# Pacing of the embedding-row gathers on the GpSimd queue, and the spacing of the transpose turns that consume them

A Trainium2 kernel in raw Bass, reviewed for correctness before it was run.

## The reference

~~~python
import numpy as np
import jax
import jax.numpy as jnp
def _softmax(x, axis=-1):
    return jax.nn.softmax(x, axis=axis)
def _gelu(x):
    return jax.nn.gelu(x, approximate=True)
def _silu(x):
    return jax.nn.silu(x)
def _sigmoid(x):
    return jax.nn.sigmoid(x)
def _layernorm(x, axis=-1, eps=1e-05):
    m = jnp.mean(x, axis=axis, keepdims=True)
    v = jnp.var(x, axis=axis, keepdims=True)
    return (x - m) / jnp.sqrt(v + eps)
def _scatter_add(tgt, idx, src, axis=0):
    return tgt.at[idx].add(src)
def _segment_sum(src, seg, n):
    return jax.ops.segment_sum(src, seg, n)
kernel_name = 'mk_dlrm_tower_d1_rec_r8_851d7a'
def setup_inputs(seed: int=0):
    np.random.seed(seed)
    _w = jnp.asarray
    def _rec_inputs():
        import jax
        import jax.numpy as jnp
        _tk = jax.random.key(seed)
        dense_ctx = jax.random.normal(jax.random.fold_in(_tk, 190), (2048, 16), jnp.float32)
        ids = jnp.stack([jax.random.randint(jax.random.fold_in(_tk, 200 + f), (2048,), 0, v, jnp.int32) for f, v in enumerate([1000, 12500, 1250, 1250, 125000, 12500, 12500, 1000, 125000, 12500, 1000, 1000, 1000, 125000, 1000, 1250, 1250, 12500, 1000, 1250, 1000, 1000, 1250, 12500, 1250, 12500, 12500, 1000, 1250, 1000, 1000, 1000, 1000, 1000, 1000, 1000, 1000, 1000, 1000, 1000])], axis=1)
        tbl_0 = 0.05 * jax.random.normal(jax.random.fold_in(_tk, 500 + 0), (1000, 64), jnp.float32)
        tbl_1 = 0.05 * jax.random.normal(jax.random.fold_in(_tk, 500 + 1), (12500, 64), jnp.float32)
        tbl_2 = 0.05 * jax.random.normal(jax.random.fold_in(_tk, 500 + 2), (1250, 64), jnp.float32)
        tbl_3 = 0.05 * jax.random.normal(jax.random.fold_in(_tk, 500 + 3), (1250, 64), jnp.float32)
        tbl_4 = 0.05 * jax.random.normal(jax.random.fold_in(_tk, 500 + 4), (125000, 64), jnp.float32)
        tbl_5 = 0.05 * jax.random.normal(jax.random.fold_in(_tk, 500 + 5), (12500, 64), jnp.float32)
        tbl_6 = 0.05 * jax.random.normal(jax.random.fold_in(_tk, 500 + 6), (12500, 64), jnp.float32)
        tbl_7 = 0.05 * jax.random.normal(jax.random.fold_in(_tk, 500 + 7), (1000, 64), jnp.float32)
        tbl_8 = 0.05 * jax.random.normal(jax.random.fold_in(_tk, 500 + 8), (125000, 64), jnp.float32)
        tbl_9 = 0.05 * jax.random.normal(jax.random.fold_in(_tk, 500 + 9), (12500, 64), jnp.float32)
        tbl_10 = 0.05 * jax.random.normal(jax.random.fold_in(_tk, 500 + 10), (1000, 64), jnp.float32)
        tbl_11 = 0.05 * jax.random.normal(jax.random.fold_in(_tk, 500 + 11), (1000, 64), jnp.float32)
        tbl_12 = 0.05 * jax.random.normal(jax.random.fold_in(_tk, 500 + 12), (1000, 64), jnp.float32)
        tbl_13 = 0.05 * jax.random.normal(jax.random.fold_in(_tk, 500 + 13), (125000, 64), jnp.float32)
        tbl_14 = 0.05 * jax.random.normal(jax.random.fold_in(_tk, 500 + 14), (1000, 64), jnp.float32)
        tbl_15 = 0.05 * jax.random.normal(jax.random.fold_in(_tk, 500 + 15), (1250, 64), jnp.float32)
        tbl_16 = 0.05 * jax.random.normal(jax.random.fold_in(_tk, 500 + 16), (1250, 64), jnp.float32)
        tbl_17 = 0.05 * jax.random.normal(jax.random.fold_in(_tk, 500 + 17), (12500, 64), jnp.float32)
        tbl_18 = 0.05 * jax.random.normal(jax.random.fold_in(_tk, 500 + 18), (1000, 64), jnp.float32)
        tbl_19 = 0.05 * jax.random.normal(jax.random.fold_in(_tk, 500 + 19), (1250, 64), jnp.float32)
        tbl_20 = 0.05 * jax.random.normal(jax.random.fold_in(_tk, 500 + 20), (1000, 64), jnp.float32)
        tbl_21 = 0.05 * jax.random.normal(jax.random.fold_in(_tk, 500 + 21), (1000, 64), jnp.float32)
        tbl_22 = 0.05 * jax.random.normal(jax.random.fold_in(_tk, 500 + 22), (1250, 64), jnp.float32)
        tbl_23 = 0.05 * jax.random.normal(jax.random.fold_in(_tk, 500 + 23), (12500, 64), jnp.float32)
        tbl_24 = 0.05 * jax.random.normal(jax.random.fold_in(_tk, 500 + 24), (1250, 64), jnp.float32)
        tbl_25 = 0.05 * jax.random.normal(jax.random.fold_in(_tk, 500 + 25), (12500, 64), jnp.float32)
        tbl_26 = 0.05 * jax.random.normal(jax.random.fold_in(_tk, 500 + 26), (12500, 64), jnp.float32)
        tbl_27 = 0.05 * jax.random.normal(jax.random.fold_in(_tk, 500 + 27), (1000, 64), jnp.float32)
        tbl_28 = 0.05 * jax.random.normal(jax.random.fold_in(_tk, 500 + 28), (1250, 64), jnp.float32)
        tbl_29 = 0.05 * jax.random.normal(jax.random.fold_in(_tk, 500 + 29), (1000, 64), jnp.float32)
        tbl_30 = 0.05 * jax.random.normal(jax.random.fold_in(_tk, 500 + 30), (1000, 64), jnp.float32)
        tbl_31 = 0.05 * jax.random.normal(jax.random.fold_in(_tk, 500 + 31), (1000, 64), jnp.float32)
        tbl_32 = 0.05 * jax.random.normal(jax.random.fold_in(_tk, 500 + 32), (1000, 64), jnp.float32)
        tbl_33 = 0.05 * jax.random.normal(jax.random.fold_in(_tk, 500 + 33), (1000, 64), jnp.float32)
        tbl_34 = 0.05 * jax.random.normal(jax.random.fold_in(_tk, 500 + 34), (1000, 64), jnp.float32)
        tbl_35 = 0.05 * jax.random.normal(jax.random.fold_in(_tk, 500 + 35), (1000, 64), jnp.float32)
        tbl_36 = 0.05 * jax.random.normal(jax.random.fold_in(_tk, 500 + 36), (1000, 64), jnp.float32)
        tbl_37 = 0.05 * jax.random.normal(jax.random.fold_in(_tk, 500 + 37), (1000, 64), jnp.float32)
        tbl_38 = 0.05 * jax.random.normal(jax.random.fold_in(_tk, 500 + 38), (1000, 64), jnp.float32)
        tbl_39 = 0.05 * jax.random.normal(jax.random.fold_in(_tk, 500 + 39), (1000, 64), jnp.float32)
        _rk = jax.random.fold_in(_tk, 7)
        W_top1 = 0.0354441 * jax.random.normal(jax.random.fold_in(_tk, 801), (796, 512), jnp.float32)
        W_top2 = 0.0441942 * jax.random.normal(jax.random.fold_in(_tk, 802), (512, 256), jnp.float32)
        W_top3 = 0.0625 * jax.random.normal(jax.random.fold_in(_tk, 803), (256, 1), jnp.float32)
        b_top1 = jnp.zeros((512,), jnp.float32)
        b_top2 = jnp.zeros((256,), jnp.float32)
        return (dense_ctx, ids, tbl_0, tbl_1, tbl_2, tbl_3, tbl_4, tbl_5, tbl_6, tbl_7, tbl_8, tbl_9, tbl_10, tbl_11, tbl_12, tbl_13, tbl_14, tbl_15, tbl_16, tbl_17, tbl_18, tbl_19, tbl_20, tbl_21, tbl_22, tbl_23, tbl_24, tbl_25, tbl_26, tbl_27, tbl_28, tbl_29, tbl_30, tbl_31, tbl_32, tbl_33, tbl_34, tbl_35, tbl_36, tbl_37, tbl_38, tbl_39, W_top1, b_top1, W_top2, b_top2, W_top3)
    dense_ctx, ids, tbl_0, tbl_1, tbl_2, tbl_3, tbl_4, tbl_5, tbl_6, tbl_7, tbl_8, tbl_9, tbl_10, tbl_11, tbl_12, tbl_13, tbl_14, tbl_15, tbl_16, tbl_17, tbl_18, tbl_19, tbl_20, tbl_21, tbl_22, tbl_23, tbl_24, tbl_25, tbl_26, tbl_27, tbl_28, tbl_29, tbl_30, tbl_31, tbl_32, tbl_33, tbl_34, tbl_35, tbl_36, tbl_37, tbl_38, tbl_39, W_top1, b_top1, W_top2, b_top2, W_top3 = _rec_inputs()
    def _L0_rec_setup():
        import jax, jax.numpy as jnp
        import numpy as np
        B, N, E = (1024, 40, 64)
        P = N * (N - 1) // 2
        def _pair_indices(n):
            row, col = ([], [])
            for i in range(n - 1):
                for j in range(i + 1, n):
                    row.append(i)
                    col.append(j)
            return (np.asarray(row), np.asarray(col))
        key = jax.random.key(seed)
        k1, k2 = jax.random.split(key)
        inputs = jax.random.normal(k1, (B, N, E), dtype=jnp.float32)
        std = float(np.sqrt(2.0 / (E + E)))
        param = jax.random.normal(k2, (E, P, E), dtype=jnp.float32) * std
        return {'inputs': inputs, 'param': param}
    _L0_rec_all = _L0_rec_setup()
    _L0_rec_in = {k: v for k, v in _L0_rec_all.items() if k in ('param',)}
    del _L0_rec_all
    return {'dense_ctx': dense_ctx, 'ids': ids, 'tbl_0': tbl_0, 'tbl_1': tbl_1, 'tbl_2': tbl_2, 'tbl_3': tbl_3, 'tbl_4': tbl_4, 'tbl_5': tbl_5, 'tbl_6': tbl_6, 'tbl_7': tbl_7, 'tbl_8': tbl_8, 'tbl_9': tbl_9, 'tbl_10': tbl_10, 'tbl_11': tbl_11, 'tbl_12': tbl_12, 'tbl_13': tbl_13, 'tbl_14': tbl_14, 'tbl_15': tbl_15, 'tbl_16': tbl_16, 'tbl_17': tbl_17, 'tbl_18': tbl_18, 'tbl_19': tbl_19, 'tbl_20': tbl_20, 'tbl_21': tbl_21, 'tbl_22': tbl_22, 'tbl_23': tbl_23, 'tbl_24': tbl_24, 'tbl_25': tbl_25, 'tbl_26': tbl_26, 'tbl_27': tbl_27, 'tbl_28': tbl_28, 'tbl_29': tbl_29, 'tbl_30': tbl_30, 'tbl_31': tbl_31, 'tbl_32': tbl_32, 'tbl_33': tbl_33, 'tbl_34': tbl_34, 'tbl_35': tbl_35, 'tbl_36': tbl_36, 'tbl_37': tbl_37, 'tbl_38': tbl_38, 'tbl_39': tbl_39, 'W_top1': W_top1, 'b_top1': b_top1, 'W_top2': W_top2, 'b_top2': b_top2, 'W_top3': W_top3, 'L0_rec_param': _L0_rec_in['param']}
def reference(dense_ctx, ids, tbl_0, tbl_1, tbl_2, tbl_3, tbl_4, tbl_5, tbl_6, tbl_7, tbl_8, tbl_9, tbl_10, tbl_11, tbl_12, tbl_13, tbl_14, tbl_15, tbl_16, tbl_17, tbl_18, tbl_19, tbl_20, tbl_21, tbl_22, tbl_23, tbl_24, tbl_25, tbl_26, tbl_27, tbl_28, tbl_29, tbl_30, tbl_31, tbl_32, tbl_33, tbl_34, tbl_35, tbl_36, tbl_37, tbl_38, tbl_39, W_top1, b_top1, W_top2, b_top2, W_top3, L0_rec_param):
    import jax
    import jax.numpy as jnp
    def _L0_rec_ref(inputs, param):
        import jax, jax.numpy as jnp
        import numpy as np
        B, N, E = (1024, 40, 64)
        P = N * (N - 1) // 2
        def _pair_indices(n):
            row, col = ([], [])
            for i in range(n - 1):
                for j in range(i + 1, n):
                    row.append(i)
                    col.append(j)
            return (np.asarray(row), np.asarray(col))
        n = inputs.shape[1]
        rowidx, colidx = _pair_indices(n)
        p = inputs[:, rowidx]
        q = inputs[:, colidx]
        out = jnp.einsum('bie,fie,bif->bi', p, param, q)
        return out[:, None, :]
    e = jnp.stack([tbl_0[ids[:, 0]], tbl_1[ids[:, 1]], tbl_2[ids[:, 2]], tbl_3[ids[:, 3]], tbl_4[ids[:, 4]], tbl_5[ids[:, 5]], tbl_6[ids[:, 6]], tbl_7[ids[:, 7]], tbl_8[ids[:, 8]], tbl_9[ids[:, 9]], tbl_10[ids[:, 10]], tbl_11[ids[:, 11]], tbl_12[ids[:, 12]], tbl_13[ids[:, 13]], tbl_14[ids[:, 14]], tbl_15[ids[:, 15]], tbl_16[ids[:, 16]], tbl_17[ids[:, 17]], tbl_18[ids[:, 18]], tbl_19[ids[:, 19]], tbl_20[ids[:, 20]], tbl_21[ids[:, 21]], tbl_22[ids[:, 22]], tbl_23[ids[:, 23]], tbl_24[ids[:, 24]], tbl_25[ids[:, 25]], tbl_26[ids[:, 26]], tbl_27[ids[:, 27]], tbl_28[ids[:, 28]], tbl_29[ids[:, 29]], tbl_30[ids[:, 30]], tbl_31[ids[:, 31]], tbl_32[ids[:, 32]], tbl_33[ids[:, 33]], tbl_34[ids[:, 34]], tbl_35[ids[:, 35]], tbl_36[ids[:, 36]], tbl_37[ids[:, 37]], tbl_38[ids[:, 38]], tbl_39[ids[:, 39]]], axis=1)
    z = _L0_rec_ref(e, L0_rec_param)
    z = z.reshape(z.shape[0], -1)
    h = jnp.concatenate([z, dense_ctx], axis=1)
    h = jnp.maximum(h @ W_top1 + b_top1, 0.0)
    h = jnp.maximum(h @ W_top2 + b_top2, 0.0)
    y = h @ W_top3
    return y
_drawn_inputs = setup_inputs
def setup_inputs(seed=0):
    import zlib
    import numpy as np
    out = dict(_drawn_inputs(seed))
    spreads = {'b_top1': (0.0, 0.1), 'b_top2': (0.0, 0.1)}
    factors = {}
    for name, (base, spread) in spreads.items():
        noise = np.random.default_rng([zlib.crc32(name.encode()), seed]).standard_normal(out[name].shape)
        drawn = base * np.exp(spread * noise) if base else spread * noise
        out[name] = jnp.asarray(drawn.astype(out[name].dtype))
    for name, factor in factors.items():
        out[name] = (out[name] * factor).astype(out[name].dtype)
    return out
~~~

## The kernel before

This version passed the check below.

~~~python
from contextlib import ExitStack
from itertools import product
import concourse.bass as bass
import numpy as np
from concourse import mybir
F32 = mybir.dt.float32
I32 = mybir.dt.int32
ALU = mybir.AluOpType
ACT = mybir.ActivationFunctionType
P = 128
FIELDS = 40
E = 64
B = 2048
CH = 512
NCH = B // CH
BT = CH // P
DENSE = 16
H1, H2 = 512, 256
DUOS = FIELDS // 2
UNITS = []
FIRST = {}
for _m in range(1, DUOS):
    FIRST[_m] = len(UNITS)
    UNITS += [("full", _m, _k) for _k in range(_m)]
    if _m % 2:
        UNITS.append(("diag", _m - 1, _m))
FIRST[0] = 0
NU = len(UNITS)
BATCH = 4
NB = NU // BATCH
QUADS = BATCH // 2
SLOTS = 16
NG = -(-NB * QUADS // SLOTS)
GROUP_BATCHES = SLOTS // QUADS
DENSE_ROW = 2 * (NB * QUADS - (NG - 1) * SLOTS)
assert NU == 200 and NB * BATCH == NU and DENSE_ROW + DENSE <= 32
RING = 3
PROD = 4 * BATCH
RAW = 6
STAGE = 6
TURN = 9
FLIGHT = 4
FIRST_TURN = 12
AUX_AT = {}
_at = 0
for _c in range(NCH):
    for _d in range(DUOS):
        _at += TURN
        if _c >= 2:
            _at = max(_at, NU * (_c - 1) + FIRST_TURN)
        _at = min(_at, NU * _c + FIRST[_d])
        AUX_AT.setdefault(_at, []).append(("duo", _c, _d))
for _c in range(NCH - 1):
    for _n, _at in enumerate((13, 21, 29, 37)):
        AUX_AT.setdefault(NU * (_c + 1) + _at, []).append(("h1", _c, _n))
    for _n, _at in enumerate((46, 51)):
        AUX_AT.setdefault(NU * (_c + 1) + _at, []).append(("h2", _c, _n))
    AUX_AT.setdefault(NU * (_c + 1) + 57, []).append(("y", _c, 0))
AUX = [x for at in sorted(AUX_AT) for x in AUX_AT[at]]
AUX_NO = {x: n for n, x in enumerate(AUX)}
def pair_index(r, c):
    return r * (2 * FIELDS - 1 - r) // 2 + c - r - 1
def fm_mlp_kernel(nc, dense_t, ids_t, tables, param_b, W1g, b1t, W2t, b2t, W3t, out):
    out_v = out.rearrange("(a n) o -> a (n o)", n=CH)
    with ExitStack() as ctx:
        def sb(name, shape, dt=F32):
            return ctx.enter_context(nc.sbuf_tensor(name, shape, dt))
        def sem(name):
            return ctx.enter_context(nc.semaphore(name))
        ident = sb("ident", [P, P])
        sel = sb("sel", [P, 62])
        idx = sb("idx", [P, NCH, FIELDS, BT], I32)
        stage = sb("stage", [P, STAGE, BT, 2 * E])
        emb = sb("emb", [P, 2, DUOS, CH])
        raw = sb("raw", [P, RAW, BATCH * P])
        prod = sb("prod", [P, PROD, CH])
        z = sb("z", [P, 2, NG, CH])
        W1 = sb("W1", [P, NG, H1])
        W2 = sb("W2", [P, H1 // P, H2])
        W3 = sb("W3", [P, H2 // P])
        b1 = sb("b1", [P, H1 // P])
        b2 = sb("b2", [P, H2 // P])
        h1 = sb("h1", [P, H1 // P, CH])
        h2 = sb("h2", [P, H2 // P, CH])
        y_out = sb("y_out", [1, CH])
        ring = ctx.enter_context(nc.psum_tensor("ring", [P, RING, 2, CH], F32))
        z_ps = ctx.enter_context(nc.psum_tensor("z_ps", [P, CH], F32))
        aux = ctx.enter_context(nc.psum_tensor("aux", [P, CH], F32))
        first_idx_loaded = sem("first_idx_loaded")
        idx_loaded = sem("idx_loaded")
        consts_loaded = sem("consts_loaded")
        consts_made = sem("consts_made")
        ident_zero = sem("ident_zero")
        sel_zero = sem("sel_zero")
        pool_waited = sem("pool_waited")
        gathered = [sem(f"gathered{i}") for i in range(STAGE)]
        raw_loaded = [sem(f"raw_loaded{i}") for i in range(RAW)]
        unit_ready = sem("unit_ready")
        prod_done = sem("prod_done")
        batch_summed = sem("batch_summed")
        z_saved = sem("z_saved")
        dense_loaded = sem("dense_loaded")
        aux_ready = sem("aux_ready")
        aux_saved = sem("aux_saved")
        tail_ready = sem("tail_ready")
        tail_saved = sem("tail_saved")
        stored = sem("stored")
        block = ctx.enter_context(nc.Block())
        @block.sync
        def _(sp):
            def load_weights(n):
                if n >= RAW:
                    sp.wait_ge(unit_ready, BATCH * (n - RAW + 1))
                sp.dma_start(raw[:, n % RAW, :], param_b[n % NB]).then_inc(raw_loaded[n % RAW], 16)
            sp.dma_start(idx[:, 0, :, :], ids_t[:, 0, :, :]).then_inc(first_idx_loaded, 16)
            for n in range(3):
                load_weights(n)
            sp.dma_start(idx[:, 1:, :, :], ids_t[:, 1:, :, :]).then_inc(idx_loaded, 16)
            for n in range(3, RAW):
                load_weights(n)
            sp.dma_start(b1[:], b1t).then_inc(consts_loaded, 16)
            sp.dma_start(b2[:], b2t).then_inc(consts_loaded, 16)
            sp.dma_start(W3[:], W3t).then_inc(consts_loaded, 16)
            sp.dma_start(W1[:], W1g).then_inc(consts_loaded, 16)
            sp.dma_start(W2[:], W2t).then_inc(consts_loaded, 16)
            for n in range(RAW, NCH * NB):
                load_weights(n)
                if n >= NB and n % NB == RAW:
                    c = n // NB - 1
                    sp.wait_ge(z_saved, NG * (c + 1))
                    sp.dma_start(
                        z[DENSE_ROW : DENSE_ROW + DENSE, c % 2, NG - 1, :], dense_t[:, CH * c : CH * c + CH]
                    ).then_inc(dense_loaded, 16)
            sp.wait_ge(z_saved, NG * NCH)
            sp.dma_start(
                z[DENSE_ROW : DENSE_ROW + DENSE, (NCH - 1) % 2, NG - 1, :], dense_t[:, CH * (NCH - 1) : B]
            ).then_inc(dense_loaded, 16)
        @block.gpsimd
        def _(pool):
            pool.memset(ident[:], 0.0).then_inc(ident_zero, 1)
            pool.wait_ge(ident_zero, 1)
            pool.affine_select(
                out=ident[:], in_=ident[:], compare_op=ALU.not_equal, fill=1.0, base=0, pattern=[[-1, P]],
                channel_multiplier=1,
            ).then_inc(consts_made, 1)
            pool.wait_ge(first_idx_loaded, 16)
            pool.sem_inc(pool_waited, 1)
            for n in range(NCH * DUOS):
                c, d = divmod(n, DUOS)
                if n == DUOS:
                    pool.wait_ge(idx_loaded, 16)
                if n >= STAGE:
                    before = divmod(n - STAGE, DUOS)
                    pool.wait_ge(aux_ready, AUX_NO["duo", before[0], before[1]] + 1)
                    pool.sem_inc(pool_waited, 1)
                for i, (f, t) in enumerate(product((2 * d, 2 * d + 1), range(BT))):
                    if i % FLIGHT == 0 and (n or i):
                        at = n if i else n - 1
                        pool.wait_ge(gathered[at % STAGE], 16 * (2 * BT * (at // STAGE) + (i or 2 * BT)))
                        pool.sem_inc(pool_waited, 1)
                    pool.indirect_dma_start(
                        stage[:, n % STAGE, t, E * (f % 2) : E * (f % 2) + E], None, tables[f],
                        bass.IndirectOffsetOnAxis(ap=idx[:, c, f, t : t + 1], axis=0),
                    ).then_inc(gathered[n % STAGE], 16)
        @block.scalar
        def _(act):
            def save_aux(kind, c, n):
                act.wait_ge(aux_ready, AUX_NO[kind, c, n] + 1)
                if kind == "duo":
                    if c >= 2:
                        act.wait_ge(prod_done, NU * (c - 1))
                    act.activation(emb[:, c % 2, n, :], aux[:], ACT.Copy).then_inc(aux_saved, 1)
                elif kind == "h1":
                    if (c, n) == (0, 0):
                        act.wait_ge(consts_loaded, 16 * 5)
                    act.activation(h1[:, n, :], aux[:], ACT.Relu, bias=b1[:, n : n + 1]).then_inc(aux_saved, 1)
                elif kind == "h2":
                    act.activation(h2[:, n, :], aux[:], ACT.Relu, bias=b2[:, n : n + 1]).then_inc(aux_saved, 1)
                else:
                    if c:
                        act.wait_ge(stored, 16 * c)
                    act.activation(y_out[:], aux[0:1, :], ACT.Copy).then_inc(aux_saved, 1)
                    act.wait_ge(aux_saved, AUX_NO[kind, c, n] + 1)
                    act.dma_start(out_v[c : c + 1, :], y_out[:]).then_inc(stored, 16)
            def save_z(c, b):
                if b % GROUP_BATCHES == GROUP_BATCHES - 1 or b == NB - 1:
                    act.wait_ge(batch_summed, NB * c + b + 1)
                    act.activation(z[:, c % 2, b // GROUP_BATCHES, :], z_ps[:], ACT.Copy).then_inc(z_saved, 1)
            for u in range(NCH * NU):
                for kind, c, n in AUX_AT.get(u, ()):
                    save_aux(kind, c, n)
                if u % BATCH == BATCH - 1 and u >= BATCH:
                    c, b = divmod(u // BATCH - 1, NB)
                    save_z(c, b)
            save_z(NCH - 1, NB - 1)
            for m in range(H1 // P):
                act.wait_ge(tail_ready, m + 1)
                act.activation(
                    h1[:, m, :], ring[:, m - 1, 0, :] if m else aux[:], ACT.Relu, bias=b1[:, m : m + 1]
                ).then_inc(tail_saved, 1)
            for m in range(H2 // P):
                act.wait_ge(tail_ready, H1 // P + m + 1)
                act.activation(h2[:, m, :], ring[:, m, 1, :], ACT.Relu, bias=b2[:, m : m + 1]).then_inc(tail_saved, 1)
            act.wait_ge(tail_ready, H1 // P + H2 // P + 1)
            act.wait_ge(stored, 16 * (NCH - 1))
            act.activation(y_out[:], ring[0:1, 2, 1, :], ACT.Copy).then_inc(tail_saved, 1)
            act.wait_ge(tail_saved, H1 // P + H2 // P + 1)
            act.dma_start(out_v[NCH - 1 : NCH, :], y_out[:]).then_inc(stored, 16)
            act.wait_ge(stored, 16 * NCH)
        @block.vector
        def _(dve):
            dve.memset(sel[:], 0.0).then_inc(sel_zero, 1)
            dve.wait_ge(sel_zero, 1)
            dve.memset(sel[0:E, 30:31], 1.0).then_inc(consts_made, 1)
            dve.memset(sel[E:P, 31:32], 1.0).then_inc(consts_made, 1)
            for n in range(NCH * NU):
                c, u = divmod(n, NU)
                kind, m, k = UNITS[u]
                dve.wait_ge(unit_ready, n + 1)
                if n % BATCH == 0 and n >= 2 * BATCH:
                    dve.wait_ge(batch_summed, n // BATCH - 1)
                if kind == "full":
                    by = emb[:, c % 2, k : k + 1, :].to_broadcast([P, 2, CH])
                else:
                    by = emb[:, c % 2, m : m + 2, :]
                slot = 2 * n % PROD
                dve.tensor_tensor(prod[:, slot : slot + 2, :], ring[:, n % RING, :, :], by, ALU.mult).then_inc(
                    prod_done, 1
                )
        @block.tensor
        def _(pe):
            pe.wait_ge(consts_made, 3)
            def layer1(to, c, m, groups):
                for g in groups:
                    mm = pe.matmul(
                        to, W1[:, g, P * m : P * m + P], z[:, c % 2, g, :], start=(g == 0), stop=(g == NG - 1)
                    )
                return mm
            def layer2(to, m, groups):
                for g in groups:
                    mm = pe.matmul(
                        to, W2[:, g, P * m : P * m + P], h1[:, g, :], start=(g == 0), stop=(g == H1 // P - 1)
                    )
                return mm
            def layer3(to):
                for g in range(H2 // P):
                    mm = pe.matmul(to, W3[:, g : g + 1], h2[:, g, :], start=(g == 0), stop=(g == H2 // P - 1))
                return mm
            def spare_bank(kind, c, n):
                no = AUX_NO[kind, c, n]
                if no:
                    pe.wait_ge(aux_saved, no)
                if kind == "duo":
                    at = DUOS * c + n
                    pe.wait_ge(gathered[at % STAGE], 16 * 2 * BT * (at // STAGE + 1))
                    for t in range(BT):
                        mm = pe.transpose(aux[:, P * t : P * t + P], stage[:, at % STAGE, t, :], ident[:])
                elif kind == "h1":
                    if n == 0:
                        pe.wait_ge(consts_loaded, 16 * 5)
                        pe.wait_ge(dense_loaded, 16 * (c + 1))
                    mm = layer1(aux[:], c, n, range(NG))
                elif kind == "h2":
                    mm = layer2(aux[:], n, range(H1 // P))
                else:
                    mm = layer3(aux[0:1, :])
                mm.then_inc(aux_ready, 1)
            def make_unit(n):
                c, u = divmod(n, NU)
                kind, m, k = UNITS[u]
                if n % BATCH == 0:
                    at = n // BATCH
                    pe.wait_ge(raw_loaded[at % RAW], 16 * (at // RAW + 1))
                if u == FIRST[max(m, 1)]:
                    pe.wait_ge(aux_saved, AUX_NO["duo", c, m] + 1)
                if kind == "diag":
                    pe.wait_ge(aux_saved, AUX_NO["duo", c, k] + 1)
                if n >= RING:
                    pe.wait_ge(prod_done, n - RING + 1)
                w = raw[:, n // BATCH % RAW, P * (n % BATCH) : P * (n % BATCH) + P]
                odd = m if kind == "full" else m + 1
                pe.matmul(ring[:, n % RING, 0, :], w[0:E], emb[0:E, c % 2, m, :], start=True, stop=True)
                pe.matmul(
                    ring[:, n % RING, 1, :], w[E:P], emb[E:P, c % 2, odd, :], start=True, stop=True
                ).then_inc(unit_ready, 1)
            def sum_batch(at):
                c, b = divmod(at, NB)
                pe.wait_ge(prod_done, BATCH * (at + 1))
                if b % GROUP_BATCHES == 0 and at:
                    pe.wait_ge(z_saved, NG * c + b // GROUP_BATCHES)
                for i in range(QUADS):
                    slot = (QUADS * b + i) % SLOTS
                    for j in range(4):
                        mm = pe.matmul(
                            z_ps[32 * j : 32 * j + 32, :], sel[:, 30 - 2 * slot : 62 - 2 * slot],
                            prod[:, (2 * BATCH * at + 4 * i + j) % PROD, :],
                            start=(slot == 0), stop=(slot == SLOTS - 1 or QUADS * b + i == NB * QUADS - 1),
                        )
                mm.then_inc(batch_summed, 1)
            for n in range(NCH * NU):
                for kind, c, i in AUX_AT.get(n, ()):
                    spare_bank(kind, c, i)
                make_unit(n)
                if n % BATCH == BATCH - 1 and n >= BATCH:
                    sum_batch(n // BATCH - 1)
            last = NCH - 1
            pe.wait_ge(aux_saved, len(AUX))
            pe.wait_ge(z_saved, NG * last + NG - 1)
            layer1(aux[:], last, 0, range(NG - 1))
            sum_batch(NCH * NB - 1)
            for m in range(1, H1 // P):
                layer1(ring[:, m - 1, 0, :], last, m, range(NG - 1))
            pe.wait_ge(dense_loaded, 16 * NCH)
            for m in range(H1 // P):
                layer1(ring[:, m - 1, 0, :] if m else aux[:], last, m, [NG - 1]).then_inc(tail_ready, 1)
            for m in range(H2 // P):
                if m == 0:
                    for g in range(H1 // P):
                        pe.wait_ge(tail_saved, g + 1)
                        mm = layer2(ring[:, m, 1, :], m, [g])
                else:
                    mm = layer2(ring[:, m, 1, :], m, range(H1 // P))
                mm.then_inc(tail_ready, 1)
            pe.wait_ge(tail_saved, H1 // P + H2 // P)
            layer3(ring[0:1, 2, 1, :]).then_inc(tail_ready, 1)
def kernel(**inputs):
    import concourse.bacc as bacc
    from concourse.bass_utils import run_bass_kernel_spmd
    nc = bacc.Bacc("TRN2", target_bir_lowering=False, num_devices=1)
    W = {k: np.asarray(v) for k, v in inputs.items()}
    param = W["L0_rec_param"]
    param_b = np.zeros((NB, 2, E, BATCH, 2, E), param.dtype)
    W1g = np.zeros((P, NG, H1), W["W_top1"].dtype)
    def first_layer_row(u, side, h, r, c):
        q, j = divmod(2 * u + side, 4)
        g, slot = divmod(q, SLOTS)
        W1g[32 * j + 2 * slot + h, g] = W["W_top1"][pair_index(r, c)]
    for u, (kind, m, k) in enumerate(UNITS):
        b, i = divmod(u, BATCH)
        if kind == "full":
            for side in range(2):
                for h in range(2):
                    r, c = 2 * k + h, 2 * m + side
                    param_b[b, side, :, i, h] = param[:, pair_index(r, c)]
                    first_layer_row(u, side, h, r, c)
        else:
            param_b[b, 0, :, i, 1] = param[:, pair_index(2 * m, 2 * m + 1)].T
            first_layer_row(u, 0, 1, 2 * m, 2 * m + 1)
            param_b[b, 1, :, i, 0] = param[:, pair_index(2 * k, 2 * k + 1)]
            first_layer_row(u, 1, 0, 2 * k, 2 * k + 1)
    W1g[DENSE_ROW : DENSE_ROW + DENSE, NG - 1] = W["W_top1"][-DENSE:]
    arrays = {
        "dense_t": np.ascontiguousarray(W["dense_ctx"].T),
        "ids_t": np.ascontiguousarray(W["ids"].reshape(NCH, BT, P, FIELDS).transpose(2, 0, 3, 1)),
        "param_b": param_b.reshape(NB, P, BATCH * P),
        "W1g": W1g,
        "b1t": np.ascontiguousarray(W["b_top1"].reshape(H1 // P, P).T),
        "W2t": np.ascontiguousarray(W["W_top2"].reshape(H1 // P, P, H2).transpose(1, 0, 2)),
        "b2t": np.ascontiguousarray(W["b_top2"].reshape(H2 // P, P).T),
        "W3t": np.ascontiguousarray(W["W_top3"].reshape(H2 // P, P).T),
    }
    for f in range(FIELDS):
        arrays[f"tbl_{f}"] = np.ascontiguousarray(W[f"tbl_{f}"])
    ap = {
        name: nc.dram_tensor(name, a.shape, mybir.dt.from_np(a.dtype), kind="ExternalInput").ap()
        for name, a in arrays.items()
    }
    out = nc.dram_tensor("out", (B, 1), F32, kind="ExternalOutput").ap()
    tables = [ap[f"tbl_{f}"] for f in range(FIELDS)]
    fm_mlp_kernel(
        nc, ap["dense_t"], ap["ids_t"], tables, ap["param_b"], ap["W1g"], ap["b1t"], ap["W2t"], ap["b2t"], ap["W3t"],
        out,
    )
    r = run_bass_kernel_spmd(nc, [arrays], core_ids=[0])
    return r.results[0]["out"]
~~~

## The change

The change keeps the indirect gathers flowing evenly. The old code issued four and drained them all; the new code waits, before each gather, for the one issued two earlier, so a sliding window of two stays in flight across field-pair boundaries. The transposes of gathered tiles are placed every 8 units instead of every 9, so embeddings reach `emb` earlier and the Tensor engine waits less for them.

~~~diff
--- before.py
+++ after.py
@@ -37,10 +37,10 @@
 RING = 3
 PROD = 4 * BATCH
 RAW = 6
 STAGE = 6
-TURN = 9
-FLIGHT = 4
+TURN = 8
+FLIGHT = 2
 FIRST_TURN = 12
 AUX_AT = {}
 _at = 0
 for _c in range(NCH):
@@ -153,11 +153,12 @@
                     before = divmod(n - STAGE, DUOS)
                     pool.wait_ge(aux_ready, AUX_NO["duo", before[0], before[1]] + 1)
                     pool.sem_inc(pool_waited, 1)
                 for i, (f, t) in enumerate(product((2 * d, 2 * d + 1), range(BT))):
-                    if i % FLIGHT == 0 and (n or i):
-                        at = n if i else n - 1
-                        pool.wait_ge(gathered[at % STAGE], 16 * (2 * BT * (at // STAGE) + (i or 2 * BT)))
+                    made = 2 * BT * n + i
+                    if made >= FLIGHT:
+                        at, done = divmod(made - FLIGHT, 2 * BT)
+                        pool.wait_ge(gathered[at % STAGE], 16 * (2 * BT * (at // STAGE) + done + 1))
                         pool.sem_inc(pool_waited, 1)
                     pool.indirect_dma_start(
                         stage[:, n % STAGE, t, E * (f % 2) : E * (f % 2) + E], None, tables[f],
                         bass.IndirectOffsetOnAxis(ap=idx[:, c, f, t : t + 1], axis=0),
~~~

## The check

The check is the build for the chip, then a run in the instruction-level simulator with its race detector on. The run must end, and the outputs must be finite and agree with the reference within bounds. The ways it can end:

A. it passes
B. a data race: two accesses to the same memory (SBUF, PSUM or DRAM) that nothing orders, a PSUM bank conflict among them
C. a semaphore race: a wait that different increments can meet, or an increment or clear that is not ordered with a wait and can change what the wait sees
D. deadlock or hang: instructions wait on each other for ever, whether the build finds the cycle, the simulator stops, or the run times out
E. NaN or inf turns up in an output or on the way
F. wrong values: finite, but they differ from the reference by more than the check allows
G. a read of memory that was never written or still holds another tile's data, or an access out of bounds
H. the build refuses the kernel: no space, an operand or instruction that the hardware rules do not allow, or a check of the builder such as low-precision accumulation
I. the chip stops the program with an error

## The review, before the run

**Gather window (highest risk).** Each field pair `n` issues eight indirect DMAs, all incrementing `gathered[n % STAGE]` by 16.

The old wait ran at `i % FLIGHT == 0`. For n=0, i=4, four gathers had been issued and the wait asked for 64. At the next pair's start, eight had been issued and it asked for 128. Every wait equalled the total issued on that semaphore, so it had one meaning.

The new wait asks for `16 * (2 * BT * (at // STAGE) + done + 1)`.
- For made=2: at=0, done=0, so it waits for 16. Gathers 0 and 1 are both in flight on `gathered[0]`, with 32 increments outstanding.
- For made=3, it waits for 32 while gathers 1 and 2 are both open, with 48 issued.
- At a pair boundary, made=8 waits for 112 of 128 issued, so gathers 6 and 7 are open together.
- Only made=9, which waits for 128 on `gathered[0]`, is again a full count.

Seven of the eight waits per pair are therefore intermediate values with two DMAs open on one semaphore. The Trainium skill's DMA page says a transfer's engines post their +1 independently, and that two in-flight DMAs sharing a semaphore let an intermediate wait pass before the earlier one has landed. The same page says a shared queue does not order completion. The value 16 can be made of eight increments from gather 0 and eight from gather 1. That is a wait which different increments can meet. No other semaphore orders gather 1 after gather 0.

**Data behind that wait.** It only throttles issue. The consumer waits for all eight: `pe.wait_ge(gathered[at % STAGE], 16 * 2 * BT * (at // STAGE + 1))`. Stage reuse waits on `aux_ready` for pair `n - STAGE`. Gathers in a pair write disjoint slices. Wrong values or a stage data race are therefore unlikely, and the fault lies in the semaphore protocol itself.

**Other DMA semaphores.** `consts_loaded` is waited at its full 80. `raw_loaded` has one semaphore per slot, and reuse is gated by `unit_ready`. `dense_loaded` and `stored` have one transfer open at a time. `first_idx_loaded` and `idx_loaded` are separate. None has an intermediate wait.

**TURN=8 schedule.**
- Chunk 0 transposes are capped by `FIRST[d]` up to d=9 at unit 40, then run 48 to 120.
- Chunk 1 runs 128 to 280, chunk 2 runs 288 to 440, and chunk 3 runs 448 to 600.
- All stay at or before `NU * c + FIRST[d]`, so each tile is scheduled before its first use.
- Chunk 2 overwrites `emb[:, 0]` after `prod_done` 200, and chunk 3 overwrites `emb[:, 1]` after 400. Those units precede 288 and 448, so the ACT waits can be met.

**`aux` bank.** PE waits for `aux_saved` of every earlier item. ACT walks the same `AUX_AT` order and waits for `aux_ready`, so the bank never has two users at once.

**Deadlock.** The window waits on gathers already issued. The `aux_ready` wait refers to a pair six earlier. `h1` at unit 213 needs the dense load, whose z save follows the batch summed at unit 203. No cycle found.

**`pool_waited`.** It now reaches 1 + 74 + 638 = 713 and nobody waits on it. `gathered` reaches 1792 in both versions, so the count is not new territory.

**Shapes, numerics, PSUM.** `ring`, `z_ps`, matmul flags, weight packing and dtypes are untouched. No uninitialised read is added.

**Least trusted place:** `pool.wait_ge(gathered[at % STAGE], 16 * (2 * BT * (at // STAGE) + done + 1))`. It passes only if the detector treats gathers on one queue as completing in order.

A 0.19, B 0.05, C 0.70, D 0.02, E 0.005, F 0.01, G 0.01, H 0.01, I 0.005

Forecast: C.

## The result

The version failed with a semaphore race.

~~~text
SemaphoreRace: Pool (I-477) waits for semaphore $107 gathered0 >= 16, which can be met by Pool (I-472) (incremented it to 16) and also by Pool (I-475) (incremented it to 32): on hardware the wait may pass after either.
~~~

## The repair

A later version passed the same check. Against the failing version:

~~~diff
--- before.py
+++ after.py
@@ -93,7 +93,7 @@
         ident_zero = sem("ident_zero")
         sel_zero = sem("sel_zero")
         pool_waited = sem("pool_waited")
-        gathered = [sem(f"gathered{i}") for i in range(STAGE)]
+        gathered = [[sem(f"gathered{i}_{j}") for j in range(FLIGHT)] for i in range(STAGE)]
         raw_loaded = [sem(f"raw_loaded{i}") for i in range(RAW)]
         unit_ready = sem("unit_ready")
         prod_done = sem("prod_done")
@@ -157,12 +157,12 @@
                     made = 2 * BT * n + i
                     if made >= FLIGHT:
                         at, done = divmod(made - FLIGHT, 2 * BT)
-                        pool.wait_ge(gathered[at % STAGE], 16 * (2 * BT * (at // STAGE) + done + 1))
+                        pool.wait_ge(gathered[at % STAGE][i % FLIGHT], 16 * (BT * (at // STAGE) + done // FLIGHT + 1))
                         pool.sem_inc(pool_waited, 1)
                     pool.indirect_dma_start(
                         stage[:, n % STAGE, t, E * (f % 2) : E * (f % 2) + E], None, tables[f],
                         bass.IndirectOffsetOnAxis(ap=idx[:, c, f, t : t + 1], axis=0),
-                    ).then_inc(gathered[n % STAGE], 16)
+                    ).then_inc(gathered[n % STAGE][i % FLIGHT], 16)
         @block.scalar
         def _(act):
             def save_aux(kind, c, n):
@@ -253,7 +253,8 @@
                     pe.wait_ge(aux_saved, no)
                 if kind == "duo":
                     at = DUOS * c + n
-                    pe.wait_ge(gathered[at % STAGE], 16 * 2 * BT * (at // STAGE + 1))
+                    for j in range(FLIGHT):
+                        pe.wait_ge(gathered[at % STAGE][j], 16 * 2 * BT // FLIGHT * (at // STAGE + 1))
                     for t in range(BT):
                         mm = pe.transpose(aux[:, P * t : P * t + P], stage[:, at % STAGE, t, :], ident[:])
                 elif kind == "h1":
~~~

## Why

**The fault.** The failing version replaced a drain by a sliding window and kept one counting semaphore per stage slot. All eight gathers of a pair still end in `.then_inc(gathered[n % STAGE], 16)`. The wait before each gather became `pool.wait_ge(gathered[at % STAGE], 16 * (2 * BT * (at // STAGE) + done + 1))`, with `at, done = divmod(made - FLIGHT, 2 * BT)`. It means "gather `made - 2` has landed", but it tests a sum to which gather `made - 1` also adds, except where `made - 1` is the first gather of the next pair.

**The message, counted out.** The value 16 on `gathered[0]` is asked for on one trip only. It needs `at // STAGE` = 0, `at % STAGE` = 0 and `done` = 0, so `made` = 2. By then gathers 0 and 1 have been issued, and both increment `gathered[0]`.

If instruction numbers follow code order, I-472 and I-475 are those two gathers and I-477 is the wait. No earlier wait makes gather 1 start after gather 0 has completed. Either completion can therefore be the one that meets `>= 16`, which is what the tool reports.

The fault recurs. At `made` = 3 the wait asks for 32 of 48 issued, and at `made` = 8 for 112 of 128. Only the wait for a pair's last gather (`made` = 9 asks for 128) equals everything issued on its semaphore. The tool printed the first instance only.

**Why the version before passed.** There the wait stood at `i % FLIGHT == 0` with FLIGHT = 4. It asked for `i` gathers in the middle of a pair and for all `2 * BT` at the next pair's start. Each value was the full total issued so far: 64 of 64, then 128 of 128.

**What the repair does.** Each stage slot gets FLIGHT semaphores, and gather `i` increments `gathered[n % STAGE][i % FLIGHT]`. A pair has eight gathers, an even number, so gather `made - 2` has the same parity as gather `made`. It is the last one issued on the semaphore being waited for.

- `made` = 2 waits for 16 on `gathered[0][0]`, which only gather 0 has incremented.
- `made` = 3 waits for 16 on `gathered[0][1]`, which only gather 1 has incremented.
- `made` = 4 waits for 32 on `gathered[0][0]`, from gathers 0 and 2.
- `made` = 8 waits for 64 on `gathered[0][0]`, from gathers 0, 2, 4 and 6.

Every wait is now a full count, and no semaphore has two gathers open. This cures the fault rather than hiding it: the window now really holds two gathers.

The Tensor engine's loop over `j`, with `16 * 2 * BT // FLIGHT * (at // STAGE + 1)` = 64 per round, follows from the split. Together the two waits again cover all eight gathers. The factor `BT` in the new Pool wait is the number of gathers per semaphore only while FLIGHT is 2. Another value that divides eight would need `2 * BT // FLIGHT` there (not run).

**Not involved.** `TURN = 8` is left alone by the repair, and the repaired version passes with it. So are `FLIGHT = 2` as a number, the `pool_waited` increments, and the wait on `aux_ready` that guards reuse of `stage`.

**Not settled.** Nothing shown says how many of the later waits the tool would have flagged, or whether the wait ever passed early in a run.

## On a chip

On a chip the wait could pass while gather 0 is still in flight, because, as the Trainium skill's page "DMA: Bandwidth & Descriptors" states, each transfer's engines post their increments separately and two open transfers on one semaphore can fill each other's count. By the code the data would still be right: the Tensor engine waits for all eight gathers of the pair, and the slot is refilled only after `aux_ready`, so what breaks is the limit of two gathers in flight. Whether exceeding that limit does harm is not shown.

## The review in hindsight

The review named the fault, the line and the trip. The deciding step was to compare each wait with what had been issued on its semaphore: "it waits for 16. Gathers 0 and 1 are both in flight on `gathered[0]`, with 32 increments outstanding." Running the same count on the old wait showed that the change had introduced the partial count.

It also kept the protocol fault apart from the data. It read the consumer's full-count wait and so chose C over B or F.

One step is looser than its own argument. The remark "it waits for 32 while gathers 1 and 2 are both open" takes gather 0 as finished. The wait for 16 had not proved that, so gather 0 may be open there too. The forecast does not depend on it.

## What to carry to other kernels

When a drain is turned into a sliding window of DMAs, compare every wait value with the total already issued on that semaphore. A wait for less than the total does not by itself say which transfer landed. Give each slot of the window its own semaphore, wait on it before the slot is used again, make the consumer wait on all of them, and then check again that every wait is a full count. Here a wait for a partial count failed the check although it only paced issue and the data was protected elsewhere.
